# A change to a kernel

A Trainium2 kernel in raw Bass. Each change is traced through the code before it is run; then its result is given, and at the end why.

## The inputs

The reference program's inputs, by name, type and shape:

~~~text
x: float32 [3125, 1024]
src: int32 [50000]
dst: int32 [50000]
L0_gnn_W: float32 [1024, 1024]
L0_gnn_att_src: float32 [4, 256]
L0_gnn_att_dst: float32 [4, 256]
L0_gnn_bias: float32 [1024]
L0_mix_Wq: float32 [1024, 1024]
L0_mix_bq: float32 [1024]
L0_mix_Wk: float32 [1024, 1024]
L0_mix_bk: float32 [1024]
L0_mix_Wv: float32 [1024, 1024]
L0_mix_bv: float32 [1024]
L0_mix_Wo: float32 [1024, 1024]
L0_mix_bo: float32 [1024]
L0_ffn_w1: float32 [1024, 512]
L0_ffn_b1: float32 [512]
L0_ffn_w2: float32 [512, 1024]
L0_ffn_b2: float32 [1024]
~~~

## The kernel

This version passes the check below. Parts that the changes do not touch are left out, as marked.

~~~python
import math
import concourse.bass as bass
from concourse import mybir
from contextlib import ExitStack
F32 = mybir.dt.float32
F32R = mybir.dt.float32r
BF16 = mybir.dt.bfloat16
I32 = mybir.dt.int32
U32 = mybir.dt.uint32
ALU = mybir.AluOpType
ACT = mybir.ActivationFunctionType
AX = mybir.AxisListType
N = 3125
D = 1024
E = 50000
H, C = 4, 256
MH, MD = 16, 64
F = 512
T = 125
NT = N // T
KB = D // 128
# ... lines 22 to 29 stand in the diff
ZW, ZN = 1527, 50
CNT = 128 * ZW * ZN
UW = 625
UB = UW // T
UC = N // UW
UN = H * UC
SLOPE = 0.2
LN_EPS = 1e-5
NEWTON = 4
LN_STEPS = 7 + 2 * NEWTON
Z_EPS = 1e-6
NEVER = -3.0e38
ROUND = 1.5 * 2.0 ** 15
# ... lines 43 to 50 stand in the diff
    def step(self, ins):
        ins.then_inc(self.sem, 1)
        self.n += 1
    def settle(self, but=0):
        self.eng.wait_ge(self.sem, self.base + self.n - but)
def gps_layer(nc, x, src, dst, gnn_w, att_src, att_dst, gnn_bias, wq, bq, wk, bk, wv, bv, wo, bo,
              w1, b1, w2, b2, out):
    counts = nc.dram_tensor("counts", (CNT,), F32).ap()
    counts_cells = counts.rearrange("(n o) -> n o", o=1)
    counts_fill = counts.rearrange("(k p w) -> k p w", k=ZN, p=128)
    counts_diagonal = counts[0:N * (N + 1)].rearrange("(a b k) -> a b k", a=T, k=N + 1)
    counts_rows = counts[0:N * N].rearrange("(d s) -> d s", s=N)
    keys_dram = nc.dram_tensor("edge_keys", (E,), F32).ap()
    xnT_dram = nc.dram_tensor("xnT", (NT * 128, KB * T), F32).ap()
    base_dram = nc.dram_tensor("base", (N, D), F32).ap()
    gat_dram = nc.dram_tensor("gat", (N, D), F32).ap()
    asrc_dram = nc.dram_tensor("asrc", (H * N,), F32).ap()
    outer = ExitStack()
    with outer:
        def keep(name, shape, dt=F32):
            return outer.enter_context(nc.sbuf_tensor(name, shape, dt))
# ... lines 72 to 79 stand in the diff
                keys_and_values(nc, st, locals())
            with ExitStack() as st:
                linear_attention(nc, st, locals())
        with ExitStack() as second:
            values_whole = second.enter_context(nc.sbuf_tensor("values", [128, NT, D], F32))
            values = values_whole[0:T]
            with ExitStack() as st:
                graph_values(nc, st, locals())
            with ExitStack() as st:
                graph_attention(nc, st, locals())
        with ExitStack() as st:
            feed_forward(nc, st, locals())
def allocators(nc, st, tag):
    def sb(name, shape, dt=F32):
        return st.enter_context(nc.sbuf_tensor(f"{tag}_{name}", shape, dt))
    def ps(name, shape):
        return st.enter_context(nc.psum_tensor(f"{tag}_{name}", shape, F32))
    def sem(name):
        return st.enter_context(nc.semaphore(f"{tag}_{name}"))
    return sb, ps, sem
def normalise(nc, chain, rows, into, stats, moments, root, seen):
# ... lines 101 to 104 left out
    chain.eng.sem_inc(seen, 1)
# ... lines 106 to 113 left out
    for _ in range(NEWTON):
        chain.settle()
        chain.step(nc.vector.scalar_tensor_tensor(out=square, in0=inverse, scalar=minus_half, in1=inverse,
                                                  op0=ALU.mult, op1=ALU.mult))
        chain.settle()
        chain.step(nc.vector.scalar_tensor_tensor(out=inverse, in0=square, scalar=1.5, in1=inverse,
                                                  op0=ALU.add, op1=ALU.mult))
# ... lines 121 to 128 left out
def rows_of(dram, g, n=T):
    return dram[bass.ds(g * n, n)]
def over_tiles(eng, body, lead=0, step=2, tail=1, chain=None, steps=0):
# ... lines 132 to 138 left out
    base = chain.base if chain else 0
# ... lines 140 to 148 left out
        chain.base = base + loops * step * steps
# ... lines 150 to 152 left out
    chain.base, chain.n = chain.base + chain.n, 0
def fixed(g, least, most=NT - 1):
    return not isinstance(g, int) or least <= g <= most
def product(nc, out, stationary, moving, blocks, before=None):
# ... lines 157 to 162 left out
def project(nc, psum, xT, w, done, halves=(0, 1), before=None):
    for half in halves:
        cols = slice(half * 512, (half + 1) * 512)
# ... lines 166 to 171 left out
def high(nc, out, source):
    return nc.scalar.activation(out, source, ACT.Copy)
# ... lines 174 to 247 stand in the diff
        self.nc, self.ident, self.raw, self.ring = nc, ident, raw, raw.shape[1]
        self.tr = ps("tr", [128, 2, KB, 128])
        self.raw_loaded = [sem(f"raw_loaded{i}") for i in range(self.ring)]
        self.turned, self.high_ready, self.low_ready = sem("turned"), sem("high_ready"), sem("low_ready")
        self.blocks = [(w, place, o) for w, place in todo for o in range(KB)]
    def load(self, sp, which):
        for r in which:
            w, _, o = self.blocks[r]
            if r >= self.ring:
                sp.wait_ge(self.turned, r - self.ring + 1)
            sp.dma_start(self.raw[:, r % self.ring, :], w[o * 128:(o + 1) * 128, :]).then_inc(self.raw_loaded[r % self.ring], 16)
    def turn(self, pe, which):
        for r in which:
            pe.wait_ge(self.raw_loaded[r % self.ring], 16 * (r // self.ring + 1))
            if r >= 2:
                pe.wait_ge(self.low_ready, r - 1)
            for i in range(KB):
                last = self.nc.tensor.transpose(self.tr[:, r % 2, i, :], self.raw[:, r % self.ring, i * 128:(i + 1) * 128], self.ident[:, :])
            last.then_inc(self.turned, 1)
    def highs(self, r):
        return sum(len(place.shape) == 4 for _, place, _ in self.blocks[:r + 1])
    def take_high(self, act, which):
        for r in which:
            _, place, o = self.blocks[r]
            if len(place.shape) == 4:
                act.wait_ge(self.turned, r + 1)
                high(self.nc, place[:, 0, :, o * 128:(o + 1) * 128], self.tr[:, r % 2, :, :]).then_inc(self.high_ready, 1)
    def take_low(self, dve, which):
        for r in which:
            _, place, o = self.blocks[r]
            cols = slice(o * 128, (o + 1) * 128)
            if len(place.shape) == 4:
                dve.wait_ge(self.high_ready, self.highs(r))
                low(self.nc, place[:, 1, :, cols], self.tr[:, r % 2, :, :], place[:, 0, :, cols]).then_inc(self.low_ready, 1)
            else:
                dve.wait_ge(self.turned, r + 1)
                self.nc.vector.tensor_copy(place[:, :, cols], self.tr[:, r % 2, :, :]).then_inc(self.low_ready, 1)
def keys_and_values(nc, st, a):
    sb, ps, sem = allocators(nc, st, "K")
    ident, edges, kv_sum, k_sum = a["ident"], a["edges"], a["kv_sum"], a["k_sum"]
    wk, wv = (sb(n, [128, 2, KB, D], F32R) for n in ("wk", "wv"))
    zeros = sb("zeros", [128, ZW])
    rows = sb("rows", [T, D])
    raw = sb("raw", [128, 5, D])
    k, v, ex, bk_row, bv_row = (raw[0:T, i, :] for i in range(5))
    stats, moments, root = sb("stats", [T, 2, 6]), sb("moments", [T, 2]), sb("root", [T, 5])
# ... lines 294 to 300 stand in the diff
        zeros_set, ident_zeroed, ident_ready = psem("zeros_set"), psem("ident_zeroed"), psem("ident_ready")
        masks_set, masks_ready, sums_zeroed = psem("masks_set"), psem("masks_ready"), psem("sums_zeroed")
        edges_loaded, keys_made, keys_stored, keys_turned, keys_copied = (
            psem("edges_loaded"), psem("keys_made"), psem("keys_stored"), psem("keys_turned"), psem("keys_copied"))
        rows_loaded = psem("rows_loaded")
        weights = SplitWeights(nc, pst, "KW", ((a["wk"], wk), (a["wv"], wv)), ident, raw)
        blocks = range(2 * KB)
        with nc.Block() as block:
            @block.sync
            def _(sp):
                for tile, e in ((src_c, a["src"]), (dst_c, a["dst"])):
                    sp.dma_start(tile[:, :, :], e.rearrange("(b c p) -> c b p", b=CB, p=CH)).then_inc(edges_loaded, 16)
                load_rows(sp, rows, a["x"][0:T, :], x_loaded)
                weights.load(sp, blocks)
                sp.wait_ge(weights.turned, len(blocks))
                for tile, row in ((bk_row, a["bk"]), (bv_row, a["bv"])):
                    sp.dma_start(tile[:, :], row.partition_broadcast(T)).then_inc(rows_loaded, 16)
                sp.wait_ge(keys_made, 1)
                sp.dma_start(a["keys_dram"].rearrange("(b c p) -> c b p", b=CB, p=CH), key_c[:, :, :]).then_inc(keys_stored, 16)
                sp.wait_ge(rows_loaded, 32)
                sp.wait_ge(keys_stored, 16)
# ... lines 322 to 336 stand in the diff
                pool.wait_ge(masks_ready, 2)
                pool.wait_ge(sums_zeroed, 2)
            @block.scalar
            def _(act):
                weights.take_high(act, blocks)
                act.wait_ge(zeros_set, 1)
            @block.vector
            def _(dve):
                nc.vector.memset(zeros[:, :], 0.0).then_inc(zeros_set, 1)
                dve.wait_ge(edges_loaded, 32)
                nc.vector.scalar_tensor_tensor(out=key_c[:, :, :], in0=dst_c[:, :, :], scalar=float(N), in1=src_c[:, :, :],
                                               op0=ALU.mult, op1=ALU.add).then_inc(keys_made, 1)
                chain = Chain(dve, first_link)
                dve.wait_ge(x_loaded, 32)
                normalise(nc, chain, rows[:, :], rows[:, :], stats, moments, root, stats_seen).then_inc(xn_ready, 1)
                dve.wait_ge(keys_turned, 1)
                nc.vector.tensor_copy(edges.keys[:, :].rearrange("p (b c) -> p b c", b=CB), ktr[0:CH, :, 0:CR]).then_inc(keys_copied, 1)
                weights.take_low(dve, blocks)
                dve.wait_ge(keys_copied, 1)
                dve.wait_ge(xn_ready, 1)
                dve.wait_ge(weights.low_ready, len(blocks))
            @block.tensor
            def _(pe):
                pe.wait_ge(ident_ready, 1)
                pe.wait_ge(keys_made, 1)
                for b in range(CB):
                    last = nc.tensor.transpose(ktr[0:CH, b, 0:CR], key_c[:, b, :], ident[0:CR, 0:CR])
                last.then_inc(keys_turned, 1)
                weights.turn(pe, blocks)
# ... lines 366 to 368 left out
    k_ps, v_ps, kv, tr = ps("k_ps", [128, D]), ps("v_ps", [128, D]), ps("kv", [MD, MH, MD]), ps("tr", [128, KB, 128])
    xT_stored, turned, xT_copied = sem("xT_stored"), sem("turned"), sem("xT_copied")
# ... lines 371 to 377 stand in the diff
        def _(sp):
            def body(g, n):
                if fixed(g, 0, NT - 2):
                    sp.wait_ge(turned, g + 1)
                    load_rows(sp, rows, rows_of(a["x"], g + 1), x_loaded)
                sp.wait_ge(xT_copied, g + 1)
                sp.dma_start(rows_of(a["xnT_dram"], g, 128), xT_whole[:, :, :].rearrange("p k t -> p (k t)")).then_inc(xT_stored, 16)
            over_tiles(sp, body)
# ... lines 386 to 404 stand in the diff
                act.wait_ge(xT_copied, g + 1)
                high(nc, xT[:, slot, 0, :, :], xT_whole[:, :, :]).then_inc(xT_high, 1)
            take(0, 0)
            def body(g, n):
                act.wait_ge(k_low, g + 1)
                nc.scalar.activation(ex[:, :], ex[:, :], ACT.Exp).then_inc(k_exp, 1)
                if fixed(g, 0, NT - 2):
                    act.wait_ge(xT_stored, g * 16 + 16)
# ... lines 413 to 419 stand in the diff
            nc.vector.memset(ones[:, :, :], 1.0).then_inc(ones_set, 1)
            chain = Chain(dve, link)
# ... lines 422 to 428 stand in the diff
                if more:
                    dve.wait_ge(x_loaded, g * 32 + 64)
                    normalise(nc, chain, rows[:, :], rows[:, :], stats, moments, root, stats_seen).then_inc(xn_ready, 1)
                dve.wait_ge(k_done, g + 1)
                nc.vector.tensor_tensor(k[:, :], k_ps[0:T, :], bk_row[:, :], ALU.add).then_inc(kb_ready, 1)
# ... lines 434 to 436 left out
                nc.vector.scalar_tensor_tensor(out=k[:, :], in0=k[:, :], scalar=0.0, in1=ex[:, :],
                                               op0=ALU.max, op1=ALU.add).then_inc(k_ready, 1)
                def values_of(half):
                    cols = slice(half * 512, (half + 1) * 512)
                    dve.wait_ge(v_done, g * 2 + half + 1)
                    nc.vector.tensor_tensor(v[:, cols], v_ps[0:T, cols], bv_row[:, cols], ALU.add).then_inc(v_ready, 1)
# ... lines 443 to 446 left out
                    low(nc, nxt[:, 1, :, :], xT_whole[:, :, :], nxt[:, 0, :, :]).then_inc(xT_low, 1)
                dve.wait_ge(k_ready, g + 1)
# ... lines 449 to 458 stand in the diff
            pe.wait_ge(xn_ready, 1)
            turn_rows(nc, tr, rows, ident, turned)
            def body(g, n):
# ... lines 462 to 465 left out
                if fixed(g, 0, NT - 2):
                    pe.wait_ge(xn_ready, g + 2)
                    turn_rows(nc, tr, rows, ident, turned)
# ... lines 469 to 477 left out
def linear_attention(nc, st, a):
    sb, ps, sem = allocators(nc, st, "Q")
    ident, edges, kv_sum, k_sum = a["ident"], a["edges"], a["kv_sum"], a["k_sum"]
# ... lines 481 to 488 left out
    with ExitStack() as pst:
        psb, pps, psem = allocators(nc, pst, "QP")
# ... lines 491 to 494 left out
        rows_loaded, ones_ready, pairs_cleared = psem("rows_loaded"), psem("ones_ready"), psem("pairs_cleared")
# ... lines 496 to 498 left out
        weights = SplitWeights(nc, pst, "QW", ((a["wo"], woT), (a["wq"], wq)), ident, raw)
        with nc.Block() as block:
            @block.sync
            def _(sp):
                weights.load(sp, range(3))
                sp.wait_ge(pairs_cleared, 1)
                sp.dma_start(kv_pairs[MD:128, :, MD:128], kv_sum[:, :, :].rearrange("p (k i) n -> p k i n", i=2)[:, :, 1, :]).then_inc(odds_placed, 16)
                weights.load(sp, range(3, 2 * KB))
                load_turned(sp, 0)
                sp.wait_ge(weights.turned, 2 * KB)
                for tile, row in ((bq_row, a["bq"]), (bo_row, a["bo"])):
                    sp.dma_start(tile[:, :], row.partition_broadcast(T)).then_inc(rows_loaded, 16)
                sp.wait_ge(rows_loaded, 32)
            @block.scalar
            def _(act):
                for j in range(KB):
                    weights.take_high(act, [KB + j])
                    act.wait_ge(mixed, j + 1)
                    high(nc, mixer[:, 0, j, :], mm[:, j % 2, :]).then_inc(mixer_high, 1)
            @block.vector
            def _(dve):
                nc.vector.memset(ones[:, :], 1.0).then_inc(ones_ready, 1)
                nc.vector.memset(kv_pairs[:, :, :], 0.0).then_inc(pairs_cleared, 1)
                dve.wait_ge(pairs_cleared, 1)
                nc.vector.tensor_copy(kv_pairs[0:MD, :, 0:MD], kv_sum[:, :, :].rearrange("p (k i) n -> p k i n", i=2)[:, :, 0, :]).then_inc(evens_placed, 1)
                dve.wait_ge(ks_done, 1)
                nc.vector.tensor_copy(ks_row[:, :], mm[0:T, 1, :]).then_inc(ks_copied, 1)
                weights.take_low(dve, range(KB))
                for j in range(KB):
                    weights.take_low(dve, [KB + j])
                    dve.wait_ge(mixer_high, j + 1)
                    low(nc, mixer[:, 1, j, :], mm[:, j % 2, :], mixer[:, 0, j, :]).then_inc(mixer_low, 1)
                dve.wait_ge(weights.low_ready, 2 * KB)
                dve.wait_ge(mixer_low, KB)
            @block.tensor
            def _(pe):
# ... lines 535 to 540 left out
                pe.wait_ge(weights.low_ready, KB)
# ... lines 542 to 562 left out
    base_ready, link = sem("base_ready"), sem("link")
    ONE = dict(lead=1, step=1, tail=1)
# ... lines 565 to 571 stand in the diff
            def body(g, n):
                if fixed(g, 0, NT - 3):
                    sp.wait_ge(xT_low, g + 2)
# ... lines 575 to 581 stand in the diff
            def keep_base(g):
                sp.wait_ge(base_ready, g + 1)
                store_rows(sp, rows_of(a["base_dram"], g), xin, base_stored)
                sp.wait_ge(base_stored, g * 32 + 32)
            over_tiles(sp, body, **(ONE | dict(tail=2)))
# ... lines 587 to 593 stand in the diff
            high(nc, xT[:, 0, :, :], xT_whole[:, :, :]).then_inc(xT_high, 1)
            def body(g, n):
                if fixed(g, 0, NT - 2):
                    act.wait_ge(q_done, g + 1)
                    act.wait_ge(xn_loaded, g * 16 + 32)
                    high(nc, xT[:, 0, :, :], xT_whole[:, :, :]).then_inc(xT_high, 1)
                act.wait_ge(q_low, g + 1)
                nc.scalar.activation(ex[:, :], ex[:, :], ACT.Exp).then_inc(q_exp, 1)
                act.wait_ge(q_turned, g + 1)
                high(nc, qT[:, 0, :, :], trq[:, :, 0:T]).then_inc(qT_high, 1)
            over_tiles(act, body, **ONE)
        @block.vector
        def _(dve):
            dve.sem_inc(mix_free, 1)
            chain = Chain(dve, link)
            chain.step(nc.vector.memset(z[:, :], 0.0))
# ... lines 610 to 616 stand in the diff
                dve.wait_ge(xin_loaded, g * 32 + 32)
                nc.vector.tensor_tensor(xin[:, :], xin[:, :], mix_ps[0:T, :], ALU.add).then_inc(mix_free, 1)
                dve.wait_ge(mix_free, g + 2)
                nc.vector.tensor_tensor(xin[:, :], xin[:, :], bo_row[:, :], ALU.add).then_inc(base_ready, 1)
            def body(g, n):
                dve.wait_ge(q_done, g + 1)
                if fixed(g, 1):
                    dve.wait_ge(q_turned, g)
                nc.vector.tensor_tensor(q[:, :], q_ps[0:T, :], bq_row[:, :], ALU.add).then_inc(qb_ready, 1)
# ... lines 626 to 631 left out
                nc.vector.scalar_tensor_tensor(out=q[:, :], in0=q[:, :], scalar=0.0, in1=ex[:, :],
                                               op0=ALU.max, op1=ALU.add).then_inc(q_plus, 1)
# ... lines 634 to 636 left out
                chain.step(nc.vector.tensor_reduce(z[:, :], qk[:, :].rearrange("p (h d) -> p h d", h=MH), AX.X, ALU.add))
                chain.settle()
                chain.step(nc.vector.tensor_scalar(z[:, :], z[:, :], Z_EPS, None, ALU.add))
# ... lines 640 to 643 left out
                nc.vector.tensor_tensor(qh, qh, rz[:, :].unsqueeze(2).to_broadcast([T, MH, MD]), ALU.mult).then_inc(q_scaled, 1)
                if fixed(g, 1):
                    finish(g - 1)
# ... lines 647 to 654 stand in the diff
            def query(g):
                pe.wait_ge(xT_low, g + 1)
# ... lines 657 to 662 left out
            def body(g, n):
                if fixed(g, 1):
# ... lines 665 to 667 left out
                if fixed(g, 0, NT - 2):
                    pe.wait_ge(qb_ready, g + 1)
                    query(g + 1)
            over_tiles(pe, body, **ONE)
# ... lines 672 to 678 stand in the diff
    xT_whole = sb("xT_whole", [128, KB, T])
    xT = sb("xT", [128, 2, 2, KB, T], F32R)
    scratch = sb("scratch", [T, 4, C], BF16)
    asrc, adst = sb("asrc", [T, H]), sb("adst", [T, H])
    v_ps = [ps(f"v_ps{i}", [128, D]) for i in range(2)]
    raw_loaded = [sem(f"raw_loaded{b}") for b in range(KB)]
# ... lines 685 to 690 left out
    with nc.Block() as block:
        @block.sync
        def _(sp):
            def load_turned(g):
                sp.dma_start(xT_whole[:, :, :].rearrange("p k t -> p (k t)"), rows_of(a["xnT_dram"], g, 128)).then_inc(xn_loaded, 16)
            load_turned(0)
            for b in range(KB):
                sp.dma_start(raw[:, b, :], a["gnn_w"][b * 128:(b + 1) * 128, :]).then_inc(raw_loaded[b], 16)
            for tile, att in ((as_row, a["att_src"]), (ad_row, a["att_dst"])):
                sp.dma_start(tile[:, :], att.rearrange("h c -> (h c)").partition_broadcast(T)).then_inc(terms_loaded, 16)
            def body(g, n):
                if fixed(g, 0, NT - 2):
# ... lines 703 to 708 stand in the diff
                act.wait_ge(raw_loaded[b], 16)
                high(nc, w[:, 0, b, :], raw[:, b, :]).then_inc(w_high, 1)
            act.wait_ge(xn_loaded, 16)
            high(nc, xT[:, 0, 0, :, :], xT_whole[:, :, :]).then_inc(xT_high, 1)
            def body(g, n):
                if fixed(g, 0, NT - 2):
                    act.wait_ge(xn_loaded, g * 16 + 32)
                    high(nc, xT[:, (n + 1) % 2, 0, :, :], xT_whole[:, :, :]).then_inc(xT_high, 1)
                act.wait_ge(done, g + 1)
                for cols in HALVES:
                    nc.scalar.activation(values[:, bass.ds(g, 1), cols], v_ps[n % 2][0:T, cols].unsqueeze(1),
                                         ACT.Copy).then_inc(copied, 1)
            over_tiles(act, body)
            act.wait_ge(copied, NT * 2 + 4)
        @block.vector
        def _(dve):
# ... lines 725 to 756 left out
        def _(pe):
            pe.sem_inc(copied, 4)
            pe.sem_inc(summed, 2)
            def body(g, n):
                pe.wait_ge(xT_low, g + 1)
                pe.wait_ge(copied, g * 2 + 2)
                pe.wait_ge(summed, g + 1)
                project(nc, v_ps[n % 2], xT[:, n % 2, :, :, :], w, done,
                        before=None if fixed(g, 1) else lambda b: pe.wait_ge(w_low, b + 1))
            over_tiles(pe, body, lead=1)
def graph_attention(nc, st, a):
    sb, ps, sem = allocators(nc, st, "G")
    ident, values, asrc_all, adst_all = a["ident"], a["values"], a["asrc_all"], a["adst_all"]
# ... lines 770 to 776 stand in the diff
    bias_row = sb("bias_row", [T, D])
    gat = sb("gat", [T, D])
    aT = sb("aT", [H * NT, T])
    top_parts, top = sb("top_parts", [T, H, UC]), sb("top", [T, H])
# ... lines 781 to 783 left out
    total_parts = sb("total_parts", [T, 2, H, UC])
# ... lines 785 to 789 left out
    row_loaded = [sem(f"row_loaded{c}") for c in range(UC)]
# ... lines 791 to 793 left out
    high_ready, low_ready, joined = sem("high_ready"), sem("low_ready"), sem("joined")
    weighted, turned, copied, multiplied = sem("weighted"), sem("turned"), sem("copied"), sem("multiplied")
    halves_ready = sem("halves_ready")
    gat_free, gat_stored, link, seen = sem("gat_free"), sem("gat_stored"), sem("link"), sem("seen")
    def unit(u, slot):
        return (u % UN) // UC, (u % UC) * UW, (slot + u // UN) % 2
    with nc.Block() as block:
        @block.sync
        def _(sp):
            sp.sem_inc(gat_free, 1)
# ... lines 804 to 807 left out
            for c in range(UC):
                cols = slice(c * UW, (c + 1) * UW)
                sp.dma_start(asrc_row[:, :, cols], a["asrc_dram"].rearrange("(h n) -> h n", h=H)[:, cols]
                             .partition_broadcast(T)).then_inc(row_loaded[c], 16)
# ... lines 812 to 823 left out
        def _(act):
# ... lines 825 to 827 left out
            def high_branch(u, slot):
                h, s, sl = unit(u, slot)
                nc.scalar.activation(probs[:, u % 4, :], asrc_row[:, h, s:s + UW], ACT.Exp,
                                     bias=shift[:, sl, h:h + 1]).then_inc(high_ready, 1)
            def low_branch(u, slot):
                h, s, sl = unit(u, slot)
                nc.scalar.activation(low[:, u % 2, :], asrc_row[:, h, s:s + UW], ACT.Exp, scale=SLOPE,
                                     bias=low_shift[:, sl, h:h + 1]).then_inc(low_ready, 1)
# ... lines 836 to 840 left out
            def body(g, n):
                slot, last = n % 2, not fixed(g, 0, NT - 2)
                for u in range(UN):
                    more = not last or u + 3 < UN
                    if more:
                        if u + 3 == UN:
                            act.wait_ge(max_ready, g * 2 + 4)
                        act.wait_ge(turned, g * UN + u + 1)
                        high_branch(u + 3, slot)
                    act.wait_ge(turned, g * UN + u + 1)
# ... lines 851 to 857 left out
        STEPS = UC + H * UC + 4 + 2 * 3
        @block.vector
        def _(dve):
# ... lines 861 to 864 left out
            def absences(slot, c):
                chain.settle()
                chain.step(nc.vector.tensor_scalar(absent[:, :], count[:, slot, c * UW:(c + 1) * UW], 0.0, NEVER,
                                                   ALU.is_equal, ALU.mult))
# ... lines 869 to 875 stand in the diff
                chain.settle()
                chain.step(nc.vector.tensor_reduce(top[:, :], top_parts[:, :, :], AX.X, ALU.max))
                chain.settle()
                chain.step(nc.vector.tensor_tensor(raised[:, :], top[:, :], bdst[:, :], ALU.add))
                chain.settle()
                chain.step(nc.vector.scalar_tensor_tensor(out=top[:, :], in0=raised[:, :], scalar=SLOPE, in1=raised[:, :],
                                                          op0=ALU.mult, op1=ALU.max))
                chain.settle()
                nc.vector.tensor_tensor(shift[:, slot, :], bdst[:, :], top[:, :], ALU.subtract).then_inc(max_ready, 1)
                nc.vector.scalar_tensor_tensor(out=low_shift[:, slot, :], in0=bdst[:, :], scalar=SLOPE, in1=top[:, :],
                                               op0=ALU.mult, op1=ALU.subtract).then_inc(max_ready, 1)
            def weigh(u, slot, count_u):
                h, s, sl = unit(u, slot)
                dve.wait_ge(low_ready, count_u)
                nc.vector.tensor_tensor(probs[:, u % 4, :], probs[:, u % 4, :], low[:, u % 2, :], ALU.max).then_inc(joined, 1)
                dve.wait_ge(joined, count_u)
                nc.vector.scalar_tensor_tensor(out=probs[:, u % 4, :], in0=probs[:, u % 4, :], scalar=1.0,
                                               in1=count[:, sl, s:s + UW], op0=ALU.min, op1=ALU.mult,
                                               accum_out=total_parts[:, sl, h, u % UC:u % UC + 1]).then_inc(weighted, 1)
# ... lines 895 to 924 left out
            def body(g, n):
                slot, last = n % 2, not fixed(g, 0, NT - 2)
# ... lines 927 to 951 left out
        def _(pe):
# ... lines 953 to 961 left out
            def body(g, n):
                slot, last = n % 2, not fixed(g, 0, NT - 2)
# ... lines 964 to 976 left out
def feed_forward(nc, st, a):
    sb, ps, sem = allocators(nc, st, "F")
# ... lines 979 to 1000 left out
    in_loaded, xn_ready, turned, xT_high, xT_low = sem("in_loaded"), sem("xn_ready"), sem("turned"), sem("xT_high"), sem("xT_low")
# ... lines 1002 to 1016 left out
    with nc.Block() as block:
        @block.sync
        def _(sp):
            sp.sem_inc(out_free, 1)
            def load(g):
                load_rows(sp, base_in, rows_of(a["base_dram"], g), in_loaded)
                load_rows(sp, gat_in, rows_of(a["gat_dram"], g), in_loaded)
# ... lines 1024 to 1046 left out
        def _(act):
# ... lines 1048 to 1054 left out
            def weights(i, w, raw):
# ... lines 1056 to 1074 left out
        def _(dve):
# ... lines 1076 to 1126 left out
            def weights(i, w, raw):
# ... lines 1128 to 1173 left out
        def _(pe):
# ... lines 1175 to 1231 left out
~~~

## The check

Each version is built for the chip and then run in the instruction-level simulator with its race detector on. The run must end, and the outputs must be finite and agree with the reference within bounds. A version can fail by a data race, a semaphore race, a deadlock, NaN or inf, wrong values, a read of memory that it has not written, or a refusal by the build. The simulator fills memory that was never written with NaN and refuses most reads of bytes that still belong to an earlier tile. The race detector takes semaphore waits and drains, with what follows from them, as order. Queue order serves between TensorE's matmuls and transposes, except in the row-tile case below; on another engine it does not order a compute instruction's write after an earlier compute instruction's read, whatever the distance. It also counts as data races, when nothing orders them, two engines on one PSUM bank and 32-partition quadrant, reads included; two matmuls from different row tiles of one tiling mode into one bank and quadrant; and two Pool instructions in which different Q7 cores both read or both write the same 16 partitions, the cores being counted from each operand's start partition. A wait on an engine's compute instruction covers its earlier compute instructions. Most reads of SBUF or PSUM bytes last written under another tensor's name are refused, padding included.

## Change 1, to the kernel above

~~~diff
--- before.py
+++ after.py
@@ -22,8 +22,12 @@
 FB = F // 128
 CH = 125
 NCH = E // CH
-PAIR = 2
-CPT1, CPT2 = 6, 10
+BATCH = 4
+CPU = 2 * BATCH
+UNITS = NCH // CPU
+UNITS_K, UNITS_Q = 15, 24
+FILLS_AHEAD = 4
+AGAIN = 1024.0
 FULL = 112
 CB = 4
 CR = NCH // CB
@@ -43,8 +47,8 @@
 KNOTS = [0.25 * i for i in range(17)]
 EVEN = [0.5 * x * math.erf(x / math.sqrt(2.0)) for x in KNOTS]
 KINKS = [4.0 * (EVEN[i + 1] - EVEN[i]) - (4.0 * (EVEN[i] - EVEN[i - 1]) if i else 0.0) for i in range(16)]
-assert NT * T == N and NCH * CH == E and (CPT1 + CPT2) * NT == NCH and UC * UW == N
-assert CNT >= N * (N + 1) and N * N + PAIR * CH <= CNT < 2 ** 24
+assert NT * T == N and NCH * CH == E and UNITS * CPU == NCH and UNITS == 2 * NT and UC * UW == N
+assert CNT >= N * (N + 1) and N * N + BATCH * CH <= CNT < 2 ** 24 and BATCH * CH < AGAIN
 class Chain:
     def __init__(self, eng, sem):
         self.eng, self.sem, self.base, self.n = eng, sem, 0, 0
@@ -72,8 +76,9 @@
         ident = keep("ident", [128, 128])
         asrc_all = keep("asrc_all", [T, H, NT])
         adst_all = keep("adst_all", [T, NT, H])
+        edges_whole = outer
         with ExitStack() as first:
-            edges = Edges(nc, first)
+            edges = Edges(nc, first, edges_whole)
             kv_sum = first.enter_context(nc.sbuf_tensor("kv_sum", [MD, MH, MD], F32))
             k_sum = first.enter_context(nc.sbuf_tensor("k_sum", [T, D], F32))
             with ExitStack() as st:
@@ -174,74 +179,80 @@
 def low(nc, out, source, high_part):
     return nc.vector.tensor_tensor(out, source, high_part.bitcast(F32), ALU.subtract)
 class Edges:
-    def __init__(self, nc, st):
-        def sb(name, shape, dt=F32):
+    def __init__(self, nc, st, whole):
+        def sb(name, shape, dt=F32, st=st):
             return st.enter_context(nc.sbuf_tensor(f"E_{name}", shape, dt))
         def sem(name):
-            return st.enter_context(nc.semaphore(f"E_{name}"))
+            return whole.enter_context(nc.semaphore(f"E_{name}"))
         self.nc = nc
-        most = max(CPT1, CPT2)
-        self.keys = sb("keys", [CH, NCH])
-        self.mask = sb("mask", [CH, 3, CH])
-        self.spare = sb("spare", [CH, PAIR])
-        self.cells = sb("cells", [CH, NCH], U32)
-        self.twins = sb("twins", [CH, NCH])
-        self.row = sb("row", [CH, most * CH])
-        self.col = sb("col", [CH, most])
-        self.scratch = sb("scratch", [CH, 4, PAIR * CH], BF16)
-        self.same = sb("same", [CH, most])
-        self.earlier = sb("earlier", [CH, most])
-        self.moved = sb("moved", [CH, most])
-        self.cells_now, self.twins_now = sb("cells_now", [CH, most], U32), sb("twins_now", [CH, most])
+        self.cells, self.keys = sb("cells", [CH, NCH], U32, whole), sb("keys", [CH, NCH], F32, whole)
+        self.twins = self.keys
+        self.cells_now, self.twins_now = sb("cells_now", [CH, 2, CPU], U32, whole), sb("twins_now", [CH, 2, CPU], F32, whole)
+        self.mask = sb("mask", [CH, 2 * BATCH - 1, CH])
+        self.spare = sb("spare", [CH, BATCH])
+        self.row = sb("row", [CH, CPU * CH])
+        self.col = sb("col", [CH, CPU])
+        self.scratch = sb("scratch", [CH, 2, BATCH * CH], BF16)
+        self.code = sb("code", [CH, CPU])
+        self.moved = sb("moved", [CH, CPU])
         self.row_loaded, self.cells_ready = sem("row_loaded"), sem("cells_ready")
         self.staged, self.scattered, self.seen = sem("staged"), sem("scattered"), sem("seen")
-    def load(self, eng, dram, g, cpt, first):
-        eng.dma_start(self.row[:, 0:cpt * CH], dram[bass.ds(g * (cpt * CH) + first * CH, cpt * CH)]
+    def load(self, eng, dram, u):
+        eng.dma_start(self.row[:, :], dram[bass.ds(u * (CPU * CH), CPU * CH)]
                       .partition_broadcast(CH)).then_inc(self.row_loaded, 16)
-    STEPS = staticmethod(lambda cpt: 1 + 2 * cpt + 3)
-    def prepare(self, dve, chain, g, cpt, first, tiles_before):
+    STEPS = 1 + CPU + 3
+    def prepare(self, dve, chain, u):
         nc = self.nc
-        now = slice(0, cpt)
-        dve.wait_ge(self.row_loaded, g * 16 + 16 * (tiles_before + 1))
+        dve.wait_ge(self.row_loaded, u * 16 + 16)
         chain.settle()
-        chain.step(nc.vector.tensor_copy(self.col[:, now], self.keys[:, bass.ds(g * cpt + first, cpt)]))
+        chain.step(nc.vector.tensor_copy(self.col[:, :], self.keys[:, bass.ds(u * CPU, CPU)]))
         chain.settle()
-        for c in range(cpt):
-            pair = self.row[:, c // PAIR * PAIR * CH:(c // PAIR + 1) * PAIR * CH]
-            mask = self.mask[:, :, :].rearrange("p a c -> p (a c)")[:, (1 - c % PAIR) * CH:(3 - c % PAIR) * CH]
+        for c in range(CPU):
+            batch = self.row[:, c // BATCH * BATCH * CH:(c // BATCH + 1) * BATCH * CH]
+            at = BATCH - 1 - c % BATCH
+            mask = self.mask[:, at:at + BATCH, :].rearrange("p a c -> p (a c)")
             if c >= 2:
-                chain.settle(but=2)
-            chain.step(nc.vector.tensor_scalar(self.scratch[:, c % 2 * 2, :], pair, self.col[:, c:c + 1], None,
-                                               ALU.is_equal, ALU.add, accum_out=self.same[:, c:c + 1]))
-            chain.step(nc.vector.scalar_tensor_tensor(out=self.scratch[:, c % 2 * 2 + 1, :], in0=pair,
+                chain.settle(but=1)
+            chain.step(nc.vector.scalar_tensor_tensor(out=self.scratch[:, c % 2, :], in0=batch,
                                                       scalar=self.col[:, c:c + 1], in1=mask, op0=ALU.is_equal,
-                                                      op1=ALU.mult, accum_out=self.earlier[:, c:c + 1]))
-        spare = self.spare[:, :].unsqueeze(1).to_broadcast([CH, cpt // PAIR, PAIR])
-        chain.step(nc.vector.tensor_tensor(self.moved[:, now].rearrange("p (c i) -> p c i", i=PAIR), spare,
-                                           self.col[:, now].rearrange("p (c i) -> p c i", i=PAIR), ALU.subtract))
+                                                      op1=ALU.mult, accum_out=self.code[:, c:c + 1]))
+        spare = self.spare[:, :].unsqueeze(1).to_broadcast([CH, CPU // BATCH, BATCH])
+        chain.step(nc.vector.tensor_tensor(self.moved[:, :].rearrange("p (c i) -> p c i", i=BATCH), spare,
+                                           self.col[:, :].rearrange("p (c i) -> p c i", i=BATCH), ALU.subtract))
         chain.settle()
-        chain.step(nc.vector.scalar_tensor_tensor(out=self.moved[:, now], in0=self.earlier[:, now], scalar=0.0,
-                                                  in1=self.moved[:, now], op0=ALU.is_gt, op1=ALU.mult))
+        chain.step(nc.vector.scalar_tensor_tensor(out=self.moved[:, :], in0=self.code[:, :], scalar=AGAIN,
+                                                  in1=self.moved[:, :], op0=ALU.is_ge, op1=ALU.mult))
+        chain.step(nc.vector.tensor_copy(self.twins[:, bass.ds(u * CPU, CPU)], self.code[:, :]))
         chain.settle()
-        chain.step(nc.vector.tensor_copy(self.twins[:, bass.ds(g * cpt + first, cpt)], self.same[:, now]))
-        chain.settle()
-        nc.vector.tensor_tensor(self.cells[:, bass.ds(g * cpt + first, cpt)], self.moved[:, now], self.col[:, now],
+        nc.vector.tensor_tensor(self.cells[:, bass.ds(u * CPU, CPU)], self.moved[:, :], self.col[:, :],
                                 ALU.add).then_inc(self.cells_ready, 1)
-    def scatter(self, pool, counts_cells, g, cpt, first, tiles_before, pairs_before):
+    def scatter_unit(self, pool, counts_cells, u, slot):
         nc = self.nc
-        pool.wait_ge(self.cells_ready, g + 1 + tiles_before)
+        pool.wait_ge(self.cells_ready, u + 1)
+        nc.gpsimd.tensor_copy(self.cells_now[:, slot, :], self.cells[:, bass.ds(u * CPU, CPU)]).then_inc(self.staged, 1)
+        nc.gpsimd.tensor_copy(self.twins_now[:, slot, :], self.twins[:, bass.ds(u * CPU, CPU)]).then_inc(self.staged, 1)
+        if fixed(u, 1, UNITS - 1):
+            pool.wait_ge(self.scattered, u * (16 * CPU))
+            pool.sem_inc(self.seen, 1)
+        pool.wait_ge(self.staged, u * 2 + 2)
         pool.sem_inc(self.seen, 1)
-        nc.gpsimd.tensor_copy(self.cells_now[:, 0:cpt], self.cells[:, bass.ds(g * cpt + first, cpt)]).then_inc(self.staged, 1)
-        nc.gpsimd.tensor_copy(self.twins_now[:, 0:cpt], self.twins[:, bass.ds(g * cpt + first, cpt)]).then_inc(self.staged, 1)
-        pool.wait_ge(self.staged, g * 2 + 2 * (tiles_before + 1))
-        pool.sem_inc(self.seen, 1)
-        for c in range(cpt):
+        for c in range(CPU):
+            if c and c % BATCH == 0:
+                pool.wait_ge(self.scattered, u * (16 * CPU) + 16 * c)
+                pool.sem_inc(self.seen, 1)
             nc.gpsimd.indirect_dma_start(
-                out=counts_cells, out_offset=bass.IndirectOffsetOnAxis(ap=self.cells_now[:, c:c + 1], axis=0),
-                in_=self.twins_now[:, c:c + 1], in_offset=None, compute_op=ALU.add).then_inc(self.scattered, 16)
-            if c % PAIR == PAIR - 1:
-                pool.wait_ge(self.scattered, g * (16 * cpt) + 16 * (PAIR * pairs_before + c + 1))
-                pool.sem_inc(self.seen, 1)
+                out=counts_cells, out_offset=bass.IndirectOffsetOnAxis(ap=self.cells_now[:, slot, c:c + 1], axis=0),
+                in_=self.twins_now[:, slot, c:c + 1], in_offset=None, compute_op=ALU.add).then_inc(self.scattered, 16)
+    def scatter(self, pool, counts_cells, first, until):
+        if first == 0:
+            self.scatter_unit(pool, counts_cells, 0, 0)
+            first = 1
+        pairs = (until - first) // 2
+        with pool.Fori(0, pairs) as i:
+            for k in range(2):
+                self.scatter_unit(pool, counts_cells, i * 2 + (first + k), (first + k) % 2)
+        if first + 2 * pairs < until:
+            self.scatter_unit(pool, counts_cells, until - 1, (until - 1) % 2)
 class SplitWeights:
     def __init__(self, nc, st, tag, todo, ident, raw):
         sb, ps, sem = allocators(nc, st, tag)
@@ -294,7 +305,7 @@
     x_loaded, xn_ready, stats_seen, first_link = sem("x_loaded"), sem("xn_ready"), sem("stats_seen"), sem("first_link")
     with ExitStack() as pst:
         psb, pps, psem = allocators(nc, pst, "KP")
-        spare_i = psb("spare_i", [CH, PAIR], I32)
+        spare_i = psb("spare_i", [CH, BATCH], I32)
         src_c, dst_c = psb("src_c", [CR, CB, CH], I32), psb("dst_c", [CR, CB, CH], I32)
         key_c = psb("key_c", [CR, CB, CH])
         ktr = pps("ktr", [128, 4, 128])
@@ -322,15 +333,16 @@
             @block.gpsimd
             def _(pool):
                 nc.gpsimd.memset(ident[:, :], 0.0).then_inc(ident_zeroed, 1)
-                nc.gpsimd.memset(edges.mask[:, 0:2, :], 1.0).then_inc(masks_set, 1)
-                nc.gpsimd.memset(edges.mask[:, 2, :], 0.0).then_inc(masks_set, 1)
-                nc.gpsimd.iota(spare_i[:, :], pattern=[[CH, PAIR]], base=N * N, channel_multiplier=1).then_inc(masks_set, 1)
+                nc.gpsimd.memset(edges.mask[:, 0:BATCH - 1, :], AGAIN).then_inc(masks_set, 1)
+                nc.gpsimd.memset(edges.mask[:, BATCH - 1:2 * BATCH - 1, :], 1.0).then_inc(masks_set, 1)
+                nc.gpsimd.iota(spare_i[:, :], pattern=[[CH, BATCH]], base=N * N, channel_multiplier=1).then_inc(masks_set, 1)
                 pool.wait_ge(ident_zeroed, 1)
                 nc.gpsimd.affine_select(out=ident[:, :], in_=ident[:, :], compare_op=ALU.not_equal, fill=1.0,
                                         base=0, pattern=[[-1, 128]], channel_multiplier=1).then_inc(ident_ready, 1)
                 pool.wait_ge(masks_set, 3)
-                nc.gpsimd.affine_select(out=edges.mask[:, 1, :], in_=edges.mask[:, 1, :], compare_op=ALU.is_gt, fill=0.0,
-                                        base=0, pattern=[[-1, CH]], channel_multiplier=1).then_inc(masks_ready, 1)
+                own = edges.mask[:, BATCH - 1, :]
+                nc.gpsimd.affine_select(out=own, in_=own, compare_op=ALU.is_ge, fill=AGAIN,
+                                        base=0, pattern=[[1, CH]], channel_multiplier=-1).then_inc(masks_ready, 1)
                 nc.gpsimd.tensor_copy(edges.spare[:, :], spare_i[:, :]).then_inc(masks_ready, 1)
                 nc.gpsimd.memset(kv_sum[:, :, :], 0.0).then_inc(sums_zeroed, 1)
                 nc.gpsimd.memset(k_sum[:, :], 0.0).then_inc(sums_zeroed, 1)
@@ -371,7 +383,8 @@
     xT_high, xT_low = sem("xT_high"), sem("xT_low")
     k_done, v_done, kv_done = sem("k_done"), sem("v_done"), sem("kv_done")
     kb_ready, k_low, k_exp, k_ready, v_ready = sem("kb_ready"), sem("k_low"), sem("k_exp"), sem("k_ready"), sem("v_ready")
-    ones_set, zero_filled, diagonal_set = sem("ones_set"), sem("zero_filled"), sem("diagonal_set")
+    ones_set, diagonal_set = sem("ones_set"), sem("diagonal_set")
+    zero_filled = [sem(f"zero_filled{i}") for i in range(FILLS_AHEAD)]
     link = sem("link")
     with nc.Block() as block:
         @block.sync
@@ -386,19 +399,24 @@
             sp.wait_ge(xT_stored, NT * 16)
         @block.gpsimd
         def _(pool):
+            for spent in (zeros_set, ident_zeroed, ident_ready, masks_set, masks_ready, sums_zeroed, edges_loaded,
+                          keys_made, keys_stored, keys_turned, keys_copied, rows_loaded, *weights.raw_loaded,
+                          weights.turned, weights.high_ready, weights.low_ready):
+                nc.gpsimd.sem_clear(spent)
             for n in range(ZN):
-                if n >= 1:
-                    pool.wait_ge(zero_filled, 16 * n)
-                pool.dma_start(a["counts_fill"][n, :, :], zeros[:, :]).then_inc(zero_filled, 16)
+                if n >= FILLS_AHEAD:
+                    pool.wait_ge(zero_filled[n % FILLS_AHEAD], 16 * (n // FILLS_AHEAD))
+                pool.dma_start(a["counts_fill"][n, :, :], zeros[:, :]).then_inc(zero_filled[n % FILLS_AHEAD], 16)
             pool.wait_ge(ones_set, 1)
-            pool.wait_ge(zero_filled, 16 * ZN)
+            for i in range(FILLS_AHEAD):
+                pool.wait_ge(zero_filled[i], 16 * len(range(i, ZN, FILLS_AHEAD)))
             with nc.allow_non_contiguous_dma("one cell of each row"):
                 pool.dma_start(a["counts_diagonal"][:, :, 0:1], ones[:, :, :]).then_inc(diagonal_set, 16)
             pool.wait_ge(diagonal_set, 16)
-            over_tiles(pool, lambda g, n: edges.scatter(pool, a["counts_cells"], g, CPT1, 0, 0, 0))
+            edges.scatter(pool, a["counts_cells"], 0, UNITS_K)
         @block.scalar
         def _(act):
-            edges.load(act, a["keys_dram"], 0, CPT1, 0)
+            edges.load(act, a["keys_dram"], 0)
             def take(g, slot):
                 act.wait_ge(turned, g + 1)
                 nc.scalar.activation(xT_whole[:, :, :], tr[:, :, 0:T], ACT.Copy).then_inc(xT_copied, 1)
@@ -413,7 +431,7 @@
                     act.wait_ge(xT_low, g + 1)
                     take(g + 1, (n + 1) % 2)
                     act.wait_ge(edges.cells_ready, g + 1)
-                    edges.load(act, a["keys_dram"], g + 1, CPT1, 0)
+                    edges.load(act, a["keys_dram"], g + 1)
             over_tiles(act, body)
         @block.vector
         def _(dve):
@@ -422,7 +440,7 @@
             chain.step(nc.vector.memset(root[:, :], 0.0))
             dve.wait_ge(xT_high, 1)
             low(nc, xT[:, 0, 1, :, :], xT_whole[:, :, :], xT[:, 0, 0, :, :]).then_inc(xT_low, 1)
-            edges.prepare(dve, chain, 0, CPT1, 0, 0)
+            edges.prepare(dve, chain, 0)
             ahead_of_tiles(chain)
             def body(g, n):
                 more = fixed(g, 0, NT - 2)
@@ -449,10 +467,10 @@
                 chain.step(nc.vector.tensor_tensor(k_sum[:, :], k_sum[:, :], k[:, :], ALU.add))
                 values_of(1)
                 if more:
-                    edges.prepare(dve, chain, g + 1, CPT1, 0, 0)
+                    edges.prepare(dve, chain, g + 1)
                 dve.wait_ge(kv_done, g + 1)
                 chain.step(nc.vector.tensor_tensor(kv_sum[:, :, :], kv_sum[:, :, :], kv[:, :, :], ALU.add))
-            over_tiles(dve, body, chain=chain, steps=LN_STEPS + 1 + Edges.STEPS(CPT1) + 1)
+            over_tiles(dve, body, chain=chain, steps=LN_STEPS + 1 + Edges.STEPS + 1)
             chain.settle()
         @block.tensor
         def _(pe):
@@ -565,7 +583,7 @@
     with nc.Block() as block:
         @block.sync
         def _(sp):
-            edges.load(sp, a["keys_dram"], 0, CPT2, CPT1 * NT)
+            edges.load(sp, a["keys_dram"], NT)
             load_rows(sp, xin, a["x"][0:T, :], xin_loaded)
             sp.wait_ge(xT_low, 1)
             load_turned(sp, 1)
@@ -575,7 +593,7 @@
                     load_turned(sp, g + 2)
                 if fixed(g, 0, NT - 2):
                     sp.wait_ge(edges.cells_ready, g + 1 + NT)
-                    edges.load(sp, a["keys_dram"], g + 1, CPT2, CPT1 * NT)
+                    edges.load(sp, a["keys_dram"], g + (NT + 1))
                 if fixed(g, 1):
                     keep_base(g - 1)
                     load_rows(sp, xin, rows_of(a["x"], g), xin_loaded)
@@ -587,7 +605,7 @@
             keep_base(NT - 1)
         @block.gpsimd
         def _(pool):
-            over_tiles(pool, lambda g, n: edges.scatter(pool, a["counts_cells"], g, CPT2, CPT1 * NT, NT, CPT1 * NT // PAIR))
+            edges.scatter(pool, a["counts_cells"], UNITS_K, UNITS_K + UNITS_Q)
         @block.scalar
         def _(act):
             act.wait_ge(xn_loaded, 16)
@@ -610,7 +628,7 @@
             ahead_of_tiles(chain)
             dve.wait_ge(xT_high, 1)
             low(nc, xT[:, 1, :, :], xT_whole[:, :, :], xT[:, 0, :, :]).then_inc(xT_low, 1)
-            edges.prepare(dve, chain, 0, CPT2, CPT1 * NT, NT)
+            edges.prepare(dve, chain, NT)
             ahead_of_tiles(chain)
             def finish(g):
                 dve.wait_ge(mixed, g + 1)
@@ -647,8 +665,8 @@
                 dve.wait_ge(qT_high, g + 1)
                 low(nc, qT[:, 1, :, :], trq[:, :, 0:T], qT[:, 0, :, :]).then_inc(qT_low, 1)
                 if fixed(g, 0, NT - 2):
-                    edges.prepare(dve, chain, g + 1, CPT2, CPT1 * NT, NT)
-            over_tiles(dve, body, chain=chain, steps=4 + Edges.STEPS(CPT2), **ONE)
+                    edges.prepare(dve, chain, g + (NT + 1))
+            over_tiles(dve, body, chain=chain, steps=4 + Edges.STEPS, **ONE)
             finish(NT - 1)
         @block.tensor
         def _(pe):
@@ -672,7 +690,7 @@
             mix(NT - 1)
 def graph_values(nc, st, a):
     sb, ps, sem = allocators(nc, st, "V")
-    values, asrc_all, adst_all = a["values"], a["asrc_all"], a["adst_all"]
+    values, asrc_all, adst_all, edges = a["values"], a["asrc_all"], a["adst_all"], a["edges"]
     w = sb("w", [128, 2, KB, D], F32R)
     as_row, ad_row = sb("as_row", [T, D]), sb("ad_row", [T, D])
     raw = a["values_whole"][:, NT - KB:NT, :]
@@ -703,6 +721,10 @@
                     sp.wait_ge(xT_low, g + 1)
                     load_turned(g + 1)
             over_tiles(sp, body)
+        @block.gpsimd
+        def _(pool):
+            edges.scatter(pool, a["counts_cells"], UNITS_K + UNITS_Q, UNITS)
+            pool.wait_ge(edges.scattered, 16 * NCH)
         @block.scalar
         def _(act):
             for b in range(KB):
@@ -770,7 +792,7 @@
     asrc_row = sb("asrc_row", [T, H, N])
     count = sb("count", [T, 2, N])
     absent = sb("absent", [T, UW], BF16)
-    scratch = sb("scratch", [T, 2, UW], BF16)
+    scratch = [tile[:, :].bitcast(BF16)[:, 0:UW] for tile in (a["edges"].cells, a["edges"].keys)]
     probs = sb("probs", [T, 4, UW])
     low = sb("low", [T, 2, UW])
     probsT = sb("probsT", [T, 2, UB, T])
@@ -869,7 +891,7 @@
             def part_of_max(n):
                 c, h = n // H, n % H
                 chain.step(nc.vector.tensor_tensor_reduce(
-                    out=scratch[:, n % 2, :], in0=absent[:, :], in1=asrc_row[:, h, c * UW:(c + 1) * UW],
+                    out=scratch[n % 2], in0=absent[:, :], in1=asrc_row[:, h, c * UW:(c + 1) * UW],
                     scale=1.0, scalar=NEVER, op0=ALU.add, op1=ALU.max, accum_out=top_parts[:, h, c:c + 1]))
             def maximum(g, slot):
                 chain.step(nc.vector.tensor_copy(bdst[:, :].unsqueeze(1), adst_all[:, bass.ds(g, 1), :]))
~~~

### Trace

1. Hunks in order.
 - Constants: BATCH 4, CPU 8, UNITS 50, UNITS_K 15, UNITS_Q 24, FILLS_AHEAD 4, AGAIN 1024.
 - gps_layer: `edges_whole = outer`, passed to Edges.
 - Edges: cells, keys (alias twins) and the two-slot cells_now/twins_now go to the outer stack. Mask has 7 blocks, one code replaces same/earlier, scratch has 2 slots. prepare, scatter_unit and scatter are rewritten.
 - keys_and_values: spare_i, the mask memsets and affine_select. Then sixteen named semaphores and the raw_loaded list are cleared, four zero_filled semaphores appear, and fills run four ahead. load and prepare take a unit index.
 - linear_attention: units NT+g are prepared, units 15 to 38 scattered.
 - graph_values: a Pool stream scatters 39 to 49.
 - graph_attention: scratch becomes bf16 views of cells and keys.

2. Sizes. NCH = 50000/125 = 400, and 400/8 = 50 = 2*25. The spare range is 500 cells from N*N = 9,765,625. CNT = 128*1527*50 = 9,772,800, which holds N*(N+1) = 9,768,750 and the spares. All values stay below 2^24. The asserts hold.

3. Does the mask mark exactly the earlier twins? For position j, `at = BATCH - 1 - c % BATCH`, so batch block b meets mask block 3-j+b.
 - j=0: blocks 3,4,5,6, the own mask followed by ones.
 - j=2: blocks 1,2,3,4, so two AGAIN blocks, own, then 1.
 - j=3: blocks 0 to 3.
 The own block keeps 1.0 where col-p >= 0 and fills 1024 where col < p. A first occurrence sums to its twin count, at most 500. A later one has at least 1024. `op0=ALU.is_ge` with AGAIN separates them. Mask values 1 and 1024 are exact in the bf16 scratch, and the accumulator output is the fp32 code tile.

4. Are four accumulates in flight disjoint? The Trainium skill's DMA page warns that overlapping accumulates lose additions and indices in one DMA must be unique. Repeats move to N*N + i*125 + p, distinct for every i and p of a batch. First occurrences keep unique keys. Diagonal cells end at N*N-1, outside the spares. The next batch waits: at c=4, `u * (16 * CPU) + 16 * c`, so u=0 waits 64, u=7 waits 960. Each unit after 0 first waits u*128. Every wait equals the total of all increments issued so far, so later completions cannot fill it early.

5. prepare on VectorE.
 - Steps: 1 col copy, 8 codes, moved twice, twins copy = 12, and `STEPS = 1 + CPU + 3` = 12. The cells write counts on cells_ready instead.
 - c=2 reuses scratch 0. `settle(but=1)` leaves only c=1 outstanding, so c=0 is complete. The same holds at c=7.
 - twins overwrites keys of unit u. The col copy that reads those keys was settled before the codes. The moved write and the twins copy touch separate bytes, and both are settled before cells.
 - Could the next col copy overtake the cells instruction that reads col? It waits row_loaded, whose load was issued after cells_ready g+1. That closes col, moved and row alike.

6. Row semaphore. ACT issues units 0 to 24, making 400. SP issues unit 25, making 416, and prepare(NT) waits 25*16+16 = 416. The last, unit 49, waits 800 after cells_ready 49. cells_ready reaches 50.

7. scatter loop trips.
 - K: unit 0, then 7 pairs, units 1 to 14 with slots 1,0.
 - Q: 12 pairs, 15 to 38, starting in slot 1.
 - V: 5 pairs, 39 to 48, then 49 in slot 1.
 Is slot reuse safe? Unit 3 copies into slot 1; unit 2 has already waited scattered >= 256, so units 0 and 1 are complete. Across the K/Q boundary, unit 15 copies into slot 1, last used by 13; unit 14 waited 14*128. staged waits 2u+2 after exactly that many copies. Both Pool copies start at partition 0, so core ownership does not cross.
 The `seen` increment after cells_ready is gone. The wait remains in front of the Pool copies, and it covers the earlier twins copy on VectorE.

8. DMAs now remain in flight when Pool's streams in the K and Q blocks end. They read cells_now/twins_now, and their sources and semaphores are on `outer`. V ends with `pool.wait_ge(edges.scattered, 16 * NCH)` = 6400, exactly 50*128, before graph_attention can load counts. Allocation order also nests: the outer tensors are entered before mask and row of `first`.

9. Fills. n=4 waits zero_filled[0] >= 16; n=49 waits [1] >= 192, its twelve earlier ones. The finals are 13,13,12,12 times 16. Each semaphore has one DMA in flight. Ranges are disjoint, and the diagonal store follows all the waits.

10. The clears. The named semaphores come from `psem` or from SplitWeights on `pst`, and pst has closed before the main block's `sem(...)` calls. Could a new semaphore such as ones_set share a number with a cleared one? Then a Pool clear would be unordered with VectorE's increment. The printed text shows no allocator rule, and the Trainium skill does not say. The earlier code starts the new semaphores at zero with no printed clear between the phases, which fits numbers not handed out at once, but clearing on exit would fit too. As for old waits, the block closes before this one starts. x_loaded, xn_ready, stats_seen and first_link, which live on, are not in the list. This remains the open point.

11. Space. K's edge buffers become about 12.9 KB, smaller than before. V prints about 203 KB, below about 208 KiB. G in bytes: values 102400, asrc_row 50000, count 25000, probs 10000, low and probsT 10000, bias_row and gat 8192, absent 1250, aT 500, parts and top 256, ident and the two attention tables 1312, edges 3328: 212,238. Removing scratch saved 2500, so net growth is 828. Several allocations are left out, so the total cannot be formed; the printed ones leave about 600 bytes.

12. The scratch views. [125,400] four-byte tiles become 800 bf16, cut to 625, with the same partitions as absent. The Pool copies that read cells and keys were followed by the staged waits, in an earlier block. The printed code only writes these views as discard output, so no read under a foreign name appears.

13. Weighing. The numeric scheme, slot reuse and semaphore totals close. The riskiest new access is the four concurrent accumulates into counts, closed by the moved cells and by `u * (16 * CPU) + 16 * c`. What remains is number reuse under the clears (a semaphore race) and a tight G space sum, neither shown to fail by printed lines. The forecast is a pass.

Verdict before the run: it passes the check (chance of passing: 70 in 100).

### Result

The version passed the check. It also gave the right result on a Trainium2 chip.

## Why change 1 passed

A near version failed with a semaphore race:

~~~text
SemaphoreRace: Pool (I-467) waits for semaphore $143 K_zero_filled >= 16, which can be met by Pool (I-462) (incremented it to 16) and also by Pool (I-465) (incremented it to 64): on hardware the wait may pass after either.
~~~

From that version to this one:

~~~diff
--- before.py
+++ after.py
@@ -384,5 +384,6 @@
     k_done, v_done, kv_done = sem("k_done"), sem("v_done"), sem("kv_done")
     kb_ready, k_low, k_exp, k_ready, v_ready = sem("kb_ready"), sem("k_low"), sem("k_exp"), sem("k_ready"), sem("v_ready")
-    ones_set, zero_filled, diagonal_set = sem("ones_set"), sem("zero_filled"), sem("diagonal_set")
+    ones_set, diagonal_set = sem("ones_set"), sem("diagonal_set")
+    zero_filled = [sem(f"zero_filled{i}") for i in range(FILLS_AHEAD)]
     link = sem("link")
     with nc.Block() as block:
@@ -399,10 +400,15 @@
         @block.gpsimd
         def _(pool):
+            for spent in (zeros_set, ident_zeroed, ident_ready, masks_set, masks_ready, sums_zeroed, edges_loaded,
+                          keys_made, keys_stored, keys_turned, keys_copied, rows_loaded, *weights.raw_loaded,
+                          weights.turned, weights.high_ready, weights.low_ready):
+                nc.gpsimd.sem_clear(spent)
             for n in range(ZN):
                 if n >= FILLS_AHEAD:
-                    pool.wait_ge(zero_filled, 16 * (n - FILLS_AHEAD + 1))
-                pool.dma_start(a["counts_fill"][n, :, :], zeros[:, :]).then_inc(zero_filled, 16)
+                    pool.wait_ge(zero_filled[n % FILLS_AHEAD], 16 * (n // FILLS_AHEAD))
+                pool.dma_start(a["counts_fill"][n, :, :], zeros[:, :]).then_inc(zero_filled[n % FILLS_AHEAD], 16)
             pool.wait_ge(ones_set, 1)
-            pool.wait_ge(zero_filled, 16 * ZN)
+            for i in range(FILLS_AHEAD):
+                pool.wait_ge(zero_filled[i], 16 * len(range(i, ZN, FILLS_AHEAD)))
             with nc.allow_non_contiguous_dma("one cell of each row"):
                 pool.dma_start(a["counts_diagonal"][:, :, 0:1], ones[:, :, :]).then_inc(diagonal_set, 16)
~~~

The easiest place to break was the zero fill, now four DMAs ahead. Here each of `zero_filled[n % FILLS_AHEAD]` has at most one DMA outstanding. Fill 4 waits for 16 on semaphore 0, which only fill 0 has raised. Fill 49 waits for 192 on semaphore 1, after its twelve earlier fills. The last waits are 208, 208, 192 and 192.

The near version put all fills on one semaphore, with `pool.wait_ge(zero_filled, 16 * (n - FILLS_AHEAD + 1))`. At fill 4 that asks for 16 with 64 already issued. The message says this: the wait "can be met by Pool (I-462) (incremented it to 16) and also by Pool (I-465) (incremented it to 64)". These are likely fills 0 and 3.

The deciding rule is in the message and on the Trainium skill's DMA page: a partial count over several DMAs in flight does not say which landed, so for a wait below the total issued the page's cure is one semaphore for each in-flight slot.

`scattered` does carry four DMAs at once, but its waits, `u * (16 * CPU)` and `u * (16 * CPU) + 16 * c`, ask for everything issued so far, so no later increment can meet them. Within a batch the accumulates hit different cells, because repeats go to the spares.

The trace in hindsight. Step 9 decided it: it recounted the fill waits and found "Each semaphore has one DMA in flight". Step 4 closed the other shared count with the full-total argument.

Step 1 is false in "sixteen named semaphores": the loop names fifteen besides `*weights.raw_loaded`.

Step 10 rested on an allocator that is not printed and left the clears open. The run reports no race from them, but does not show what they are needed for. Step 11 rested on left-out allocations; the accepted build settles that the space suffices. Step 13 ranked the accumulates as riskiest, whereas the near version broke at the fills.

To carry over. When a change lets several DMAs run ahead, compare each wait's value with the total already issued on that semaphore. If it is less, and an increment that the wait does not count is not ordered after those it counts, give each in-flight slot its own semaphore.
